# Graph edge aggregation with node MLP, then top-two mixture of experts

A Trainium2 kernel in Tile, and a series of changes to it. Each change is traced through the code, then its result is given.

Edges, 800 to each of 125 partitions, are loaded in chunks into `sc` tiles; VectorE scans form running sums and maxima per destination node, TensorE counts edges per node from one-hot tiles, and `carry` joins the chunks. GpSimd then gathers each node's last scan row, which is joined with a carry row and stored in `agg_d`, and a branch recomputes the sums and maxima if the destinations are not sorted. A loop over groups of four node tiles normalizes, runs the node MLP on TensorE and picks two experts; the rows are scattered to expert blocks, run through block matmuls, gathered back, normalized and stored. Dependences between engines and DMAs are tracked by Tile, and a pool's slots are reused only after their last use. All SBUF pools open at one time share its space, where each tile is rounded up to 32 bytes per partition; the Trainium skill, page "SBUF — State Buffer", gives about 208 KiB usable per partition, counted here as 212,992 bytes; the build's own count is slightly lower.

## The reference

~~~python
import numpy as np
import jax
import jax.numpy as jnp
def _softmax(x, axis=-1):
    return jax.nn.softmax(x, axis=axis)
def _gelu(x):
    return jax.nn.gelu(x, approximate=True)
def _silu(x):
    return jax.nn.silu(x)
def _sigmoid(x):
    return jax.nn.sigmoid(x)
def _layernorm(x, axis=-1, eps=1e-05):
    m = jnp.mean(x, axis=axis, keepdims=True)
    v = jnp.var(x, axis=axis, keepdims=True)
    return (x - m) / jnp.sqrt(v + eps)
def _scatter_add(tgt, idx, src, axis=0):
    return tgt.at[idx].add(src)
def _segment_sum(src, seg, n):
    return jax.ops.segment_sum(src, seg, n)
kernel_name = 'mk_gnn_ffn_d1_gnn_r8_071fa7'
def setup_inputs(seed: int=0):
    np.random.seed(seed)
    _w = jnp.asarray
    def _rec_inputs():
        import jax
        import jax.numpy as jnp
        _gk = jax.random.key(seed)
        x = -0.0003713 + 1 * jax.random.normal(jax.random.fold_in(_gk, 1), (6250, 256), jnp.float32)
        src = jax.random.randint(jax.random.fold_in(_gk, 2), (100000,), 0, 6250, jnp.int32)
        dst = jnp.minimum((6250 * jax.random.uniform(jax.random.fold_in(_gk, 3), (100000,)) ** 2.0).astype(jnp.int32), 49999)
        _o = jnp.argsort(dst, stable=True)
        src = src[_o]
        dst = dst[_o]
        edge_attr_96 = -4.21973e-05 + 0.999841 * jax.random.normal(jax.random.fold_in(_gk, 12), (100000, 96), jnp.float32)
        return (x, src, dst, edge_attr_96)
    x, src, dst, edge_attr_96 = _rec_inputs()
    def _L0_gnn_setup():
        import jax, jax.numpy as jnp
        import numpy as np
        N_NODES = 6250
        N_EDGES = 100000
        EDGE_F = 96
        NODE_F = 256
        GLOB_F = 64
        HIDDEN = 1024
        N_GRAPHS = 8
        MLP_IN = NODE_F + 3 * EDGE_F + GLOB_F
        key = jax.random.key(seed)
        ks = jax.random.split(key, 9)
        x = jax.random.normal(ks[0], (N_NODES, NODE_F), dtype=jnp.float32)
        edge_attr = jax.random.normal(ks[1], (N_EDGES, EDGE_F), dtype=jnp.float32)
        u = jax.random.normal(ks[2], (N_GRAPHS, GLOB_F), dtype=jnp.float32)
        W1 = jax.random.normal(ks[3], (MLP_IN, HIDDEN), dtype=jnp.float32) * (1.0 / np.sqrt(MLP_IN))
        b1 = jax.random.normal(ks[4], (HIDDEN,), dtype=jnp.float32) * 0.01
        W2 = jax.random.normal(ks[5], (HIDDEN, NODE_F), dtype=jnp.float32) * (1.0 / np.sqrt(HIDDEN))
        b2 = jax.random.normal(ks[6], (NODE_F,), dtype=jnp.float32) * 0.01
        edge_index = jax.random.randint(ks[7], (2, N_EDGES), 0, N_NODES, dtype=jnp.int64 if jax.config.jax_enable_x64 else jnp.int32)
        batch = jnp.sort(jax.random.randint(ks[8], (N_NODES,), 0, N_GRAPHS, dtype=jnp.int32))
        return {'x': x, 'edge_attr': edge_attr, 'u': u, 'W1': W1, 'b1': b1, 'W2': W2, 'b2': b2, 'edge_index': edge_index, 'batch': batch}
    _L0_gnn_all = _L0_gnn_setup()
    _L0_gnn_in = {k: v for k, v in _L0_gnn_all.items() if k in ('u', 'W1', 'b1', 'W2', 'b2')}
    del _L0_gnn_all
    def _L0_ffn_setup():
        import jax, jax.numpy as jnp
        import numpy as np
        B, S, H, F, E, K = (8, 512, 256, 512, 16, 2)
        EPS = 1e-05
        key = jax.random.key(seed)
        ks = jax.random.split(key, 9)
        sc = 0.02
        return {'x': jax.random.normal(ks[0], (B, S, H), dtype=jnp.float32), 'gate_w': jax.random.normal(ks[1], (H, E), dtype=jnp.float32) * sc, 'gate_b': jnp.zeros((E,), dtype=jnp.float32), 'w1': jax.random.normal(ks[2], (E, H, F), dtype=jnp.float32) * sc, 'b1': jnp.zeros((E, F), dtype=jnp.float32), 'w2': jax.random.normal(ks[3], (E, F, H), dtype=jnp.float32) * sc, 'b2': jnp.zeros((E, H), dtype=jnp.float32), 'gamma': jnp.ones((H,), dtype=jnp.float32), 'beta': jnp.zeros((H,), dtype=jnp.float32)}
    _L0_ffn_all = _L0_ffn_setup()
    _L0_ffn_in = {k: v for k, v in _L0_ffn_all.items() if k in ('gate_w', 'gate_b', 'w1', 'b1', 'w2', 'b2', 'gamma', 'beta')}
    del _L0_ffn_all
    return {'x': x, 'src': src, 'dst': dst, 'edge_attr_96': edge_attr_96, 'L0_gnn_u': _L0_gnn_in['u'], 'L0_gnn_W1': _L0_gnn_in['W1'], 'L0_gnn_b1': _L0_gnn_in['b1'], 'L0_gnn_W2': _L0_gnn_in['W2'], 'L0_gnn_b2': _L0_gnn_in['b2'], 'L0_ffn_gate_w': _L0_ffn_in['gate_w'], 'L0_ffn_gate_b': _L0_ffn_in['gate_b'], 'L0_ffn_w1': _L0_ffn_in['w1'], 'L0_ffn_b1': _L0_ffn_in['b1'], 'L0_ffn_w2': _L0_ffn_in['w2'], 'L0_ffn_b2': _L0_ffn_in['b2'], 'L0_ffn_gamma': _L0_ffn_in['gamma'], 'L0_ffn_beta': _L0_ffn_in['beta']}
def reference(x, src, dst, edge_attr_96, L0_gnn_u, L0_gnn_W1, L0_gnn_b1, L0_gnn_W2, L0_gnn_b2, L0_ffn_gate_w, L0_ffn_gate_b, L0_ffn_w1, L0_ffn_b1, L0_ffn_w2, L0_ffn_b2, L0_ffn_gamma, L0_ffn_beta):
    import jax
    import jax.numpy as jnp
    def _L0_gnn_ref(x, edge_attr, u, W1, b1, W2, b2, edge_index, batch):
        import jax, jax.numpy as jnp
        import numpy as np
        N_NODES = 6250
        N_EDGES = 100000
        EDGE_F = 96
        NODE_F = 256
        GLOB_F = 64
        HIDDEN = 1024
        N_GRAPHS = 8
        MLP_IN = NODE_F + 3 * EDGE_F + GLOB_F
        col = edge_index[1]
        n = x.shape[0]
        out1 = jax.ops.segment_sum(edge_attr, col, num_segments=n)
        cnt = jax.ops.segment_sum(jnp.ones((edge_attr.shape[0], 1), edge_attr.dtype), col, num_segments=n)
        out2 = jax.ops.segment_max(edge_attr, col, num_segments=n)
        out2 = jnp.where(cnt > 0, out2, jnp.zeros_like(out2))
        out3 = out1 / jnp.maximum(cnt, 1.0)
        h = jnp.concatenate([x, out1, out2, out3, u[batch]], axis=1)
        h = jax.nn.relu(h @ W1 + b1) @ W2 + b2
        return h + x
    def _L0_ffn_ref(x, gate_w, gate_b, w1, b1, w2, b2, gamma, beta):
        import jax, jax.numpy as jnp
        import numpy as np
        B, S, H, F, E, K = (8, 512, 256, 512, 16, 2)
        EPS = 1e-05
        gate_logits = x @ gate_w + gate_b
        topk_vals, topk_idx = jax.lax.top_k(gate_logits, K)
        topk_w = jax.nn.softmax(topk_vals, axis=-1)
        h = jax.nn.relu(jnp.einsum('bsh,ehf->bsef', x, w1) + b1)
        expert_out = jnp.einsum('bsef,efh->bseh', h, w2) + b2
        sel = jnp.take_along_axis(expert_out, topk_idx[:, :, :, None], axis=2)
        moe = jnp.sum(topk_w[..., None] * sel, axis=2)
        y = x + moe
        mu = jnp.mean(y, axis=-1, keepdims=True)
        var = jnp.var(y, axis=-1, keepdims=True)
        return (y - mu) / jnp.sqrt(var + EPS) * gamma + beta
    edge_index = jnp.stack([src, dst])
    batch0 = jnp.zeros((6250,), jnp.int32)
    x = x + _L0_gnn_ref(_layernorm(x, axis=-1), edge_attr_96, L0_gnn_u, L0_gnn_W1, L0_gnn_b1, L0_gnn_W2, L0_gnn_b2, edge_index, batch0)
    x = x + _L0_ffn_ref(_layernorm(x, axis=-1)[None], L0_ffn_gate_w, L0_ffn_gate_b, L0_ffn_w1, L0_ffn_b1, L0_ffn_w2, L0_ffn_b2, L0_ffn_gamma, L0_ffn_beta)[0]
    return x
~~~

## The kernel

This version passes the check below.

~~~python
from contextlib import ExitStack
import concourse.bass as bass
import concourse.tile as tile
from concourse import mybir
from concourse.bass import IndirectOffsetOnAxis, ds
from concourse.masks import make_identity
from concourse._compat import with_exitstack
F32 = mybir.dt.float32
BF16 = mybir.dt.bfloat16
I32 = mybir.dt.int32
U32 = mybir.dt.uint32
AF = mybir.ActivationFunctionType
OP = mybir.AluOpType
AX = mybir.AxisListType
PSUM = bass.MemoryType.PSUM
DRAM = bass.MemoryType.DRAM
P = 125
LO = 64
GS = 4
FS = 5
BLK = 128
BIG = 3.4028234663852886e38
EPS = 1e-05
@with_exitstack
def kernel_body(
    ctx: ExitStack,
    tc: tile.TileContext,
    x: bass.AP,
    dst: bass.AP,
    edge: bass.AP,
    u: bass.AP,
    w1: bass.AP,
    b1: bass.AP,
    w2: bass.AP,
    b2: bass.AP,
    gate_w: bass.AP,
    gate_b: bass.AP,
    wpack: bass.AP,
    eb2: bass.AP,
    gamma: bass.AP,
    beta: bass.AP,
    out: bass.AP,
):
    nc = tc.nc
    N, D = x.shape
    E, EF = edge.shape
    GF = u.shape[1]
    HID = w1.shape[1]
    NE = gate_w.shape[1]
    NT = N // P
    EJ = E // P
    DC = D // 128
    HC = HID // 128
    FF = 512
    FC = FF // 128
    W2O = DC * FF
    B1O = W2O + FC * D
    WROW = B1O + FC
    HI = -(-N // LO)
    CH = next(c for c in (80, 50, 40, 20, 10, 5, 1) if EJ % c == 0)
    NB = (2 * N - NE) // BLK + NE
    assert N == NT * P and E == EJ * P and HI <= 128 and NT <= 128 and NT % FS == 0
    assert wpack.shape[1] == WROW and D == DC * 128 and GF <= 128 and EF <= 128
    dram = ctx.enter_context(tc.tile_pool(name="dram", bufs=1, space=DRAM))
    scan_d = dram.tile([E, 2 * EF], F32, name="scan_d")
    carry_d = dram.tile([P, 2 * EF], F32, name="carry_d")
    rp_d = dram.tile([1, 1 + HI * LO], F32, name="rp_d")
    agg_d = dram.tile([N, 2 * EF], F32, name="agg_d")
    xg_d = dram.tile([NB * BLK, D], F32, name="xg_d")
    yg_d = dram.tile([NB * BLK, D], F32, name="yg_d")
    const = ctx.enter_context(tc.tile_pool(name="const", bufs=1))
    ident = const.tile([128, 128], F32, name="ident")
    make_identity(nc, ident)
    ones = const.tile([128, 128], F32, name="ones")
    nc.gpsimd.memset(ones, 1.0)
    row_i = const.tile([128, 128], F32, name="row_i")
    nc.gpsimd.iota(row_i, pattern=[[1, 128]], base=0, channel_multiplier=0,
                   allow_small_or_imprecise_dtypes=True)
    part_i = const.tile([128, 1], F32, name="part_i")
    nc.gpsimd.iota(part_i, pattern=[[0, 1]], base=0, channel_multiplier=1,
                   allow_small_or_imprecise_dtypes=True)
    before = const.tile([128, 128], F32, name="before")
    nc.vector.tensor_scalar(before, row_i, part_i, None, op0=OP.is_gt)
    meta = ctx.enter_context(tc.tile_pool(name="meta", bufs=1))
    ne_n = meta.tile([P, NT], F32, name="ne_n")
    rc_n = meta.tile([P, NT], F32, name="rc_n")
    cross = meta.tile([P, NT], F32, name="cross")
    gate_m = meta.tile([P, NT], F32, name="gate_m")
    last_i = meta.tile([P, NT], I32, name="last_i")
    prev_i = meta.tile([P, NT], I32, name="prev_i")
    unsorted = meta.tile([1, 1], I32, name="unsorted")
    with tc.tile_pool(name="e1", bufs=1) as e1, tc.tile_pool(name="oh", bufs=2) as ohp, \
            tc.tile_pool(name="sc", bufs=2) as scp, tc.tile_pool(name="cr", bufs=2) as crp, \
            tc.tile_pool(name="eps", bufs=1, space=PSUM) as eps:
        di = e1.tile([P, EJ], I32, name="di")
        dp = e1.tile([P, EJ], I32, name="dp")
        nc.sync.dma_start(di, dst.rearrange("(p j) -> p j", j=EJ))
        nc.vector.memset(dp[0:1, 0:1], -1)
        nc.scalar.dma_start(dp[0:1, 1:EJ], dst[0:EJ - 1].rearrange("(a j) -> a j", a=1))
        nc.scalar.dma_start(dp[1:P, :], dst[EJ - 1:E - 1].rearrange("(p j) -> p j", j=EJ))
        edge_v = edge.rearrange("(p j) f -> p j f", j=EJ)
        scan_v = scan_d.rearrange("(p j) f -> p j f", j=EJ)
        def load_edges(c):
            t = scp.tile([P, CH, 2 * EF], F32, name="sc")
            nc.sync.dma_start(t[:, :, 0:EF], edge_v[:, c * CH:(c + 1) * CH, :])
            return t
        keep = e1.tile([P, EJ], F32, name="keep")
        bar = e1.tile([P, EJ], F32, name="bar")
        viol = e1.tile([P, EJ], F32, name="viol")
        nc.vector.tensor_tensor(keep, di, dp, op=OP.is_equal)
        nc.vector.tensor_scalar(bar, keep, 2.0, -1.0, op0=OP.mult, op1=OP.add)
        nc.vector.tensor_scalar(bar, bar, BIG, None, op0=OP.mult)
        red = e1.tile([P, 2], F32, name="red")
        nc.vector.tensor_tensor(viol, dp, di, op=OP.is_gt)
        nc.vector.tensor_reduce(red[:, 0:1], viol, AX.X, OP.max)
        nc.vector.tensor_reduce(red[:, 1:2], keep, AX.X, OP.min)
        ps_v = eps.tile([1, 1], F32, name="ps_v")
        nc.tensor.matmul(ps_v, red[:, 0:1], ones[:P, 0:1], start=True, stop=True)
        nc.vector.tensor_copy(unsorted, ps_v)
        hi_i = e1.tile([P, EJ], I32, name="hi_i")
        lo_i = e1.tile([P, EJ], I32, name="lo_i")
        hi_b = e1.tile([P, EJ], BF16, name="hi_b")
        lo_b = e1.tile([P, EJ], BF16, name="lo_b")
        nc.vector.tensor_scalar(hi_i, di, 6, None, op0=OP.arith_shift_right)
        nc.vector.tensor_scalar(lo_i, di, LO - 1, None, op0=OP.bitwise_and)
        nc.vector.tensor_copy(hi_b, hi_i)
        nc.vector.tensor_copy(lo_b, lo_i)
        row_b = e1.tile([P, 128], BF16, name="row_b")
        nc.vector.tensor_copy(row_b, row_i[:P])
        ps_c = eps.tile([HI, LO], F32, name="ps_c")
        JB = next(j for j in (20, 10, 5, 1) if CH % j == 0)
        def count(c):
            for j0 in range(c * CH, (c + 1) * CH, JB):
                oh = ohp.tile([P, JB, HI], BF16, name="oh")
                ol = ohp.tile([P, JB, LO], BF16, name="ol")
                for o, v, n in ((oh, hi_b, HI), (ol, lo_b, LO)):
                    nc.vector.tensor_tensor(o, v[:, j0:j0 + JB, None].to_broadcast([P, JB, n]),
                                            row_b[:, None, 0:n].to_broadcast([P, JB, n]), op=OP.is_equal)
                for j in range(JB):
                    nc.tensor.matmul(ps_c, oh[:, j, :], ol[:, j, :], start=(j0 + j == 0),
                                     stop=(j0 + j == EJ - 1))
        carry = None
        for c in range(EJ // CH):
            t = load_edges(c)
            count(c)
            s = slice(c * CH, (c + 1) * CH)
            nxt = crp.tile([P, 2 * EF], F32, name="carry")
            for f in range(EF):
                nc.vector.tensor_tensor_scan(
                    t[:, :, EF + f], bar[:, s], t[:, :, f],
                    -BIG if carry is None else carry[:, EF + f:EF + f + 1], op0=OP.min, op1=OP.max)
                nc.vector.tensor_tensor_scan(
                    t[:, :, f], keep[:, s], t[:, :, f],
                    0.0 if carry is None else carry[:, f:f + 1], op0=OP.mult, op1=OP.add)
            nc.vector.tensor_copy(nxt, t[:, CH - 1, :])
            nc.scalar.dma_start(scan_v[:, s, :], t)
            carry = nxt
        kb = eps.tile([EF, P], F32, name="kb")
        nc.tensor.transpose(kb, red[:, 1:2].to_broadcast([P, EF]), ident[:P, :P])
        kp = e1.tile([EF, 2, P], F32, name="kp")
        nc.vector.tensor_copy(kp[:, 0, :], kb)
        nc.vector.tensor_scalar(kp[:, 1, :], kb, 2.0, -1.0, op0=OP.mult, op1=OP.add)
        nc.vector.tensor_scalar(kp[:, 1, :], kp[:, 1, :], BIG, None, op0=OP.mult)
        tl = eps.tile([EF, 2, P], F32, name="tl")
        st = e1.tile([EF, 2, P], F32, name="st")
        for h in range(2):
            nc.tensor.transpose(tl[:, h, :], carry[:, h * EF:(h + 1) * EF], ident[:P, :P])
        nc.vector.tensor_tensor_scan(st[:, 0, :], kp[:, 0, :], tl[:, 0, :], 0.0, op0=OP.mult, op1=OP.add)
        nc.vector.tensor_tensor_scan(st[:, 1, :], kp[:, 1, :], tl[:, 1, :], -BIG, op0=OP.min, op1=OP.max)
        sb = eps.tile([P, 2 * EF], F32, name="sb")
        for h in range(2):
            nc.tensor.transpose(sb[:, h * EF:(h + 1) * EF], st[:, h, :], ident[:EF, :EF])
        ct = e1.tile([P, 2 * EF], F32, name="ct")
        nc.scalar.copy(ct, sb)
        nc.scalar.dma_start(carry_d, ct)
        cnt = e1.tile([HI, LO], F32, name="cnt")
        rp = e1.tile([HI, LO], F32, name="rp")
        nc.scalar.copy(cnt, ps_c)
        nc.vector.tensor_tensor_scan(rp, ones[:HI, :LO], cnt, 0.0, op0=OP.mult, op1=OP.add)
        ps_r = eps.tile([HI, 1], F32, name="ps_r")
        nc.tensor.matmul(ps_r, before[:HI, :HI], rp[:, LO - 1:LO], start=True, stop=True)
        off = e1.tile([HI, 1], F32, name="off")
        nc.vector.tensor_copy(off, ps_r)
        nc.vector.tensor_scalar(rp, rp, off, None, op0=OP.add)
        zero1 = e1.tile([1, 1], F32, name="zero1")
        nc.vector.memset(zero1, 0.0)
        nc.scalar.dma_start(rp_d[:, 0:1], zero1)
        nc.scalar.dma_start(rp_d[0, 1:1 + HI * LO].rearrange("(h l) -> h l", l=LO), rp)
        rows = e1.tile([NT, P + 1], F32, name="rows")
        nc.sync.dma_start(rows, bass.AP(tensor=rp_d.tensor, offset=rp_d.offset, ap=[[P, NT], [1, P + 1]]))
        tm = e1.tile([NT, 4, P], F32, name="tm")
        nc.vector.tensor_copy(tm[:, 0, :], rows[:, 0:P])
        nc.vector.tensor_scalar(tm[:, 1, :], rows[:, 1:P + 1], -1.0, 0.0, op0=OP.add, op1=OP.max)
        nc.vector.tensor_tensor(tm[:, 3, :], rows[:, 1:P + 1], rows[:, 0:P], op=OP.subtract)
        nc.vector.tensor_scalar(tm[:, 2, :], tm[:, 3, :], 1.0, None, op0=OP.min)
        nc.vector.tensor_scalar(tm[:, 3, :], tm[:, 3, :], 1.0, None, op0=OP.max)
        nc.vector.reciprocal(tm[:, 3, :], tm[:, 3, :])
        ps_m = eps.tile([P, 4, NT], F32, name="ps_m")
        for i in range(4):
            nc.tensor.transpose(ps_m[:, i, :], tm[:, i, :], ident[:NT, :NT])
        sl = e1.tile([P, 2, NT], F32, name="sl")
        nc.vector.tensor_copy(sl, ps_m[:, 0:2, :])
        nc.vector.tensor_copy(ne_n, ps_m[:, 2, :])
        nc.vector.tensor_copy(rc_n, ps_m[:, 3, :])
        nc.vector.tensor_copy(last_i, sl[:, 1, :])
        bound = e1.tile([P, P - 1], F32, name="bound")
        nc.gpsimd.iota(bound, pattern=[[EJ, P - 1]], base=EJ, channel_multiplier=0,
                       allow_small_or_imprecise_dtypes=True)
        pe = e1.tile([P, NT], F32, name="pe")
        TB = next(b for b in (10, 5, 1) if NT % b == 0)
        for t0 in range(0, NT, TB):
            cmp = ohp.tile([P, TB, P - 1], F32, name="cmp", bufs=1)
            nc.vector.tensor_tensor(cmp, sl[:, 1, t0:t0 + TB, None].to_broadcast([P, TB, P - 1]),
                                    bound[:, None, :].to_broadcast([P, TB, P - 1]), op=OP.is_ge)
            nc.vector.tensor_reduce(pe[:, t0:t0 + TB], cmp, AX.X, OP.add)
        pb = e1.tile([P, NT], F32, name="pb")
        nc.vector.tensor_scalar(pb, pe, -1.0, 0.0, op0=OP.add, op1=OP.max)
        nc.vector.tensor_copy(prev_i, pb)
        nc.vector.tensor_scalar(pe, pe, float(EJ), None, op0=OP.mult)
        nc.vector.tensor_tensor(cross, pe, sl[:, 0, :], op=OP.is_gt)
        nc.vector.tensor_scalar(gate_m, cross, 2.0, -1.0, op0=OP.mult, op1=OP.add)
        nc.vector.tensor_scalar(gate_m, gate_m, BIG, None, op0=OP.mult)
    wgt = ctx.enter_context(tc.tile_pool(name="wgt", bufs=1))
    w1x = wgt.tile([128, DC, HID], F32, name="w1x")
    w1a = wgt.tile([EF, 3, HID], F32, name="w1a")
    w1u = wgt.tile([GF, HID], F32, name="w1u")
    w2s = wgt.tile([128, HC, D], F32, name="w2s")
    b1c = wgt.tile([128, HC], F32, name="b1c")
    u0 = wgt.tile([GF, 1], F32, name="u0")
    gws = wgt.tile([128, DC, NE], F32, name="gws")
    gbs = wgt.tile([P, NE], F32, name="gbs")
    b2b = wgt.tile([P, D], F32, name="b2b")
    gmb = wgt.tile([P, D], F32, name="gmb")
    btb = wgt.tile([P, D], F32, name="btb")
    eb2s = wgt.tile([NE, D], F32, name="eb2s")
    nc.sync.dma_start(w1x, w1[0:D].rearrange("(k p) h -> p k h", p=128))
    nc.sync.dma_start(w1a, w1[D:D + 3 * EF].rearrange("(k p) h -> p k h", p=EF))
    nc.sync.dma_start(w1u, w1[D + 3 * EF:D + 3 * EF + GF])
    nc.sync.dma_start(w2s, w2.rearrange("(k p) d -> p k d", p=128))
    nc.sync.dma_start(b1c, b1.rearrange("(k p) -> p k", p=128))
    nc.sync.dma_start(u0, u[0:1].rearrange("a g -> g a"))
    nc.sync.dma_start(gws, gate_w.rearrange("(k p) e -> p k e", p=128))
    nc.sync.dma_start(eb2s, eb2)
    for t, src in ((gbs, gate_b), (b2b, b2), (gmb, gamma), (btb, beta)):
        nc.sync.dma_start(t, bass.AP(tensor=src.tensor, offset=src.offset,
                                     ap=[[0, P], [1, src.shape[0]]]))
    with tc.tile_pool(name="ga", bufs=6) as ga:
        for t in range(NT):
            g = ga.tile([P, 2 * EF], F32, name="g")
            cg = ga.tile([P, 2 * EF], F32, name="cg")
            nc.gpsimd.indirect_dma_start(out=g, out_offset=None, in_=scan_d[:, :],
                                         in_offset=IndirectOffsetOnAxis(ap=last_i[:, t:t + 1], axis=0))
            nc.gpsimd.indirect_dma_start(out=cg, out_offset=None, in_=carry_d[:, :],
                                         in_offset=IndirectOffsetOnAxis(ap=prev_i[:, t:t + 1], axis=0))
            nc.vector.scalar_tensor_tensor(g[:, 0:EF], cg[:, 0:EF], cross[:, t:t + 1], g[:, 0:EF],
                                           op0=OP.mult, op1=OP.add)
            nc.vector.scalar_tensor_tensor(g[:, EF:], cg[:, EF:], gate_m[:, t:t + 1], g[:, EF:],
                                           op0=OP.min, op1=OP.max)
            nc.sync.dma_start(agg_d[t * P:(t + 1) * P, :], g)
    with tc.If(nc.values_load(unsorted[0:1, 0:1]) != 0):
        with tc.tile_pool(name="ua", bufs=1) as ua, tc.tile_pool(name="ub", bufs=2) as ub, \
                tc.tile_pool(name="ups", bufs=2, space=PSUM) as ups:
            acc = ua.tile([EF, 2, N], F32, name="acc")
            nc.vector.memset(acc[:, 0], 0.0)
            nc.vector.memset(acc[:, 1], -BIG)
            dst_v = dst.rearrange("(a b) -> a b", b=P)
            with tc.For_i(0, EJ, 1) as i:
                et = ub.tile([P, EF], F32, name="et")
                dt_ = ub.tile([1, P], I32, name="dt_")
                nc.sync.dma_start(et, edge[ds(i * P, P), :])
                nc.sync.dma_start(dt_, dst_v[ds(i, 1), :])
                pt = ups.tile([EF, P], F32, name="pt")
                nc.tensor.transpose(pt, et, ident[:P, :P])
                for j in range(P):
                    v = nc.vector.value_load(dt_[0:1, j:j + 1], min_val=0, max_val=N - 1)
                    for h, op in ((0, OP.add), (1, OP.max)):
                        nc.vector.tensor_tensor(acc[:, h, ds(v, 1)], acc[:, h, ds(v, 1)], pt[:, j:j + 1], op=op)
            for t in range(NT):
                po = ups.tile([P, 2 * EF], F32, name="po")
                ob = ub.tile([P, 2 * EF], F32, name="ob")
                for h in range(2):
                    nc.tensor.transpose(po[:, h * EF:(h + 1) * EF], acc[:, h, t * P:(t + 1) * P], ident[:EF, :EF])
                nc.scalar.copy(ob, po)
                nc.sync.dma_start(agg_d[t * P:(t + 1) * P, :], ob)
    res = ctx.enter_context(tc.tile_pool(name="res", bufs=1))
    X1 = res.tile([P, NT, D], F32, name="X1")
    X2 = res.tile([P, NT, D], F32, name="X2")
    V8 = res.tile([P, NT, 8], F32, name="V8")
    I8 = res.tile([P, NT, 8], U32, name="I8")
    eps_t = const.tile([P, 1], F32, name="eps_t")
    nc.vector.memset(eps_t, EPS)
    def norm(pool, outs, ins, tag):
        n = len(ins)
        mv = pool.tile([P, n, 2], F32, name="mv" + tag)
        for i, a in enumerate(ins):
            bs = pool.tile([P, 6], F32, name="bs" + tag)
            nc.vector.bn_stats(bs, a)
            nc.vector.bn_aggr(mv[:, i, :], bs)
        rs = pool.tile([P, n], F32, name="rs" + tag)
        nc.scalar.activation(rs, mv[:, :, 1], AF.Sqrt, bias=eps_t)
        nc.vector.reciprocal(rs, rs)
        for i, (o, a) in enumerate(zip(outs, ins)):
            nc.vector.tensor_scalar(o, a, mv[:, i, 0:1], rs[:, i:i + 1], op0=OP.subtract, op1=OP.mult)
    with tc.tile_pool(name="ld", bufs=2) as ld, tc.tile_pool(name="wk", bufs=2) as wk, \
            tc.tile_pool(name="ht", bufs=HC + 2) as htp, tc.tile_pool(name="gt", bufs=2) as gtp, \
            tc.tile_pool(name="sm", bufs=4) as sm, \
            tc.tile_pool(name="pT", bufs=3, space=PSUM) as pTp, tc.tile_pool(name="pH", bufs=2, space=PSUM) as pHp, \
            tc.tile_pool(name="pO", bufs=2, space=PSUM) as pOp, tc.tile_pool(name="pG", bufs=1, space=PSUM) as pGp:
        c1 = gtp.tile([128, HC], F32, name="c1", bufs=1)
        ps_u = pGp.tile([128, HC], F32, name="pg")
        for m in range(HC):
            nc.tensor.matmul(ps_u[:, m:m + 1], w1u[:, m * 128:(m + 1) * 128], u0, start=True, stop=True)
        nc.vector.tensor_add(c1, ps_u, b1c)
        zrow = gtp.tile([128, D], F32, name="zrow", bufs=1)
        nc.gpsimd.memset(zrow, 0.0)
        nc.gpsimd.dma_start(xg_d.rearrange("(b p) d -> p b d", p=128),
                            zrow[:, None, :].to_broadcast([128, NB, D]))
        for t0 in range(0, NT, GS):
            n = min(GS, NT - t0)
            r0, r1 = t0 * P, (t0 + n) * P
            xt, xn = X1[:, t0:t0 + n, :], X2[:, t0:t0 + n, :]
            at = ld.tile([P, GS, 2 * EF], F32, name="at")
            nc.sync.dma_start(xt, x[r0:r1].rearrange("(i p) d -> p i d", p=P))
            nc.sync.dma_start(at[:, :n], agg_d[r0:r1, :].rearrange("(i p) d -> p i d", p=P))
            norm(sm, [xn[:, i, :] for i in range(n)], [xt[:, i, :] for i in range(n)], "a")
            a3 = wk.tile([P, GS, 3 * EF], F32, name="a3", bufs=1)
            nc.gpsimd.tensor_tensor(a3[:, :n, 0:2 * EF], at[:, :n],
                                    ne_n[:, t0:t0 + n, None].to_broadcast([P, n, 2 * EF]), op=OP.mult)
            nc.gpsimd.tensor_tensor(a3[:, :n, 2 * EF:], a3[:, :n, 0:EF],
                                    rc_n[:, t0:t0 + n, None].to_broadcast([P, n, EF]), op=OP.mult)
            nc.gpsimd.tensor_tensor(xt, xt, b2b[:, None, :].to_broadcast([P, n, D]), op=OP.add)
            nc.gpsimd.tensor_tensor(xt, xt, xn, op=OP.add)
            inT = wk.tile([128, DC + 3, GS * P], F32, name="inT")
            for k in range(DC + 3):
                rows_k = 128 if k < DC else EF
                pT = pTp.tile([128, GS * P], F32, name="pT")
                for i in range(n):
                    src = xn[:, i, k * 128:(k + 1) * 128] if k < DC else a3[:, i, (k - DC) * EF:(k - DC + 1) * EF]
                    nc.tensor.transpose(pT[:rows_k, i * P:(i + 1) * P], src, ident[:P, :P])
                if k % 2:
                    nc.scalar.copy(inT[:rows_k, k, :n * P], pT[:rows_k, :n * P])
                else:
                    nc.vector.tensor_copy(inT[:rows_k, k, :n * P], pT[:rows_k, :n * P])
            hT = []
            for m in range(HC):
                pH = pHp.tile([128, GS * P], F32, name="pH")
                ms = slice(m * 128, (m + 1) * 128)
                for k in range(DC + 3):
                    if k < DC:
                        nc.tensor.matmul(pH[:, :n * P], w1x[:, k, ms], inT[:, k, :n * P], start=(k == 0), stop=False)
                    else:
                        nc.tensor.matmul(pH[:, :n * P], w1a[:, k - DC, ms], inT[:EF, k, :n * P], start=False,
                                         stop=(k == DC + 2))
                h = htp.tile([128, GS * P], F32, name="hT")
                nc.scalar.activation(h[:, :n * P], pH[:, :n * P], AF.Relu, bias=c1[:, m:m + 1])
                hT.append(h)
            for i in range(n):
                pO = pOp.tile([P, D], F32, name="pO")
                for m in range(HC):
                    nc.tensor.matmul(pO, hT[m][:, i * P:(i + 1) * P], w2s[:, m, :], start=(m == 0), stop=(m == HC - 1))
                nc.vector.tensor_add(xt[:, i, :], pO, xt[:, i, :])
            norm(sm, [xn[:, i, :] for i in range(n)], [xt[:, i, :] for i in range(n)], "b")
            for i in range(n):
                t = t0 + i
                pG = pGp.tile([128, DC, P], F32, name="pg")
                for k in range(DC):
                    nc.tensor.transpose(pG[:, k, :], xn[:, i, k * 128:(k + 1) * 128], ident[:P, :P])
                gT = gtp.tile([128, DC, P], F32, name="gT")
                nc.scalar.copy(gT, pG)
                pL = pOp.tile([P, D], F32, name="pO")
                for k in range(DC):
                    nc.tensor.matmul(pL[:, :NE], gT[:, k, :], gws[:, k, :], start=(k == 0), stop=(k == DC - 1))
                lg = gtp.tile([P, NE], F32, name="lg")
                nc.vector.tensor_add(lg, pL[:, :NE], gbs)
                nc.vector.max(V8[:, t, :], lg)
                nc.vector.max_index(I8[:, t, :], V8[:, t, :], lg)
            nc.gpsimd.tensor_tensor(xt, xt, btb[:, None, :].to_broadcast([P, n, D]), op=OP.add)
    wts = res.tile([P, 2, NT], F32, name="wts")
    pos_i = res.tile([P, 2, NT], I32, name="pos_i")
    widx = res.tile([128, NB], I32, name="widx")
    ohe = res.tile([NE, NB], F32, name="ohe")
    with tc.tile_pool(name="rt", bufs=1) as rt, tc.tile_pool(name="rps", bufs=1, space=PSUM) as rps:
        dv = rt.tile([P, NT], F32, name="dv")
        nc.vector.tensor_sub(dv, V8[:, :, 1], V8[:, :, 0])
        nc.scalar.activation(dv, dv, AF.Exp)
        nc.vector.tensor_scalar(wts[:, 0, :], dv, 1.0, None, op0=OP.add)
        nc.vector.reciprocal(wts[:, 0, :], wts[:, 0, :])
        nc.vector.tensor_mul(wts[:, 1, :], wts[:, 0, :], dv)
        i2 = rt.tile([P, 2, NT], F32, name="i2")
        mk = rt.tile([P, 2, NT, NE], F32, name="mk")
        for k in range(2):
            nc.vector.tensor_copy(i2[:, k, :], I8[:, :, k])
            nc.vector.tensor_tensor(mk[:, k], i2[:, k, :, None].to_broadcast([P, NT, NE]),
                                    row_i[:P, None, 0:NE].to_broadcast([P, NT, NE]), op=OP.is_equal)
        mm = rt.tile([P, NT, NE], F32, name="mm")
        nc.vector.tensor_add(mm, mk[:, 0], mk[:, 1])
        rank = rt.tile([P, NT, NE], F32, name="rank")
        tot = rt.tile([128, NT, NE], F32, name="tot")
        TS = 512 // NE
        for a in range(0, NT, TS):
            z = min(NT, a + TS)
            pr = rps.tile([P, TS, NE], F32, name="pr")
            pt = rps.tile([128, TS, NE], F32, name="pt")
            nc.tensor.matmul(pr[:, :z - a], before[:P, :P], mm[:, a:z], start=True, stop=True)
            nc.tensor.matmul(pt[:, :z - a], ones[:P, :], mm[:, a:z], start=True, stop=True)
            nc.vector.tensor_copy(rank[:, a:z], pr[:, :z - a])
            nc.scalar.copy(tot[:, a:z], pt[:, :z - a])
        run = rt.tile([128, NT, NE], F32, name="run")
        for e in range(NE):
            nc.vector.tensor_tensor_scan(run[:, :, e], ones[:, :NT], tot[:, :, e], 0.0, op0=OP.mult, op1=OP.add)
        nbi = rt.tile([128, NE], I32, name="nbi")
        nbf = rt.tile([128, NE], F32, name="nbf")
        cum = rt.tile([128, NE], F32, name="cum")
        base = rt.tile([128, NE], F32, name="base")
        nc.vector.tensor_scalar(nbi, run[:, NT - 1, :], float(BLK - 1), None, op0=OP.add)
        nc.vector.tensor_scalar(nbi, nbi, 7, None, op0=OP.arith_shift_right)
        nc.vector.tensor_copy(nbf, nbi)
        nc.vector.tensor_tensor_scan(cum, ones[:, :NE], nbf, 0.0, op0=OP.mult, op1=OP.add)
        nc.vector.tensor_sub(base, cum, nbf)
        nc.vector.tensor_scalar(base, base, float(BLK), None, op0=OP.mult)
        nc.vector.tensor_sub(run, run, tot)
        nc.vector.tensor_add(rank, rank, run[:P])
        nc.vector.tensor_tensor(rank, rank, base[:P, None, :].to_broadcast([P, NT, NE]), op=OP.add)
        posf = rt.tile([P, 2, NT], F32, name="posf")
        for k in range(2):
            nc.vector.tensor_mul(mk[:, k], mk[:, k], rank)
            nc.vector.tensor_reduce(posf[:, k, :], mk[:, k], AX.X, OP.add)
        nc.vector.tensor_copy(pos_i, posf)
        blk = rt.tile([128, NB], F32, name="blk")
        nc.gpsimd.iota(blk, pattern=[[1, NB]], base=0, channel_multiplier=0, allow_small_or_imprecise_dtypes=True)
        ge = rt.tile([128, NB, NE], F32, name="ge")
        nc.vector.tensor_tensor(ge, blk[:, :, None].to_broadcast([128, NB, NE]),
                                cum[:, None, :].to_broadcast([128, NB, NE]), op=OP.is_ge)
        eb = rt.tile([128, NB], F32, name="eb")
        nc.vector.tensor_reduce(eb, ge, AX.X, OP.add)
        nc.vector.tensor_scalar(eb, eb, float(NE - 1), None, op0=OP.min)
        nc.vector.tensor_scalar(widx, eb, 128.0, part_i, op0=OP.mult, op1=OP.add)
        nc.vector.tensor_scalar(ohe, eb[:NE], part_i[:NE], None, op0=OP.is_equal)
    for t in range(NT):
        for k in range(2):
            s = nc.gpsimd.indirect_dma_start(out=xg_d[:, :],
                                             out_offset=IndirectOffsetOnAxis(ap=pos_i[:, k, t:t + 1], axis=0),
                                             in_=X2[:, t, :], in_offset=None)
            tc.declare_no_dep(s.ins, group="rows", reason="each row has a place of its own")
            tc.add_to_no_dep_group("rows", s.ins)
    with tc.tile_pool(name="wp", bufs=4) as wpp, tc.tile_pool(name="xg", bufs=6) as xgp, \
            tc.tile_pool(name="bk", bufs=3) as bk, \
            tc.tile_pool(name="pX", bufs=2, space=PSUM) as pXp, tc.tile_pool(name="pB", bufs=2, space=PSUM) as pBp, \
            tc.tile_pool(name="pY", bufs=2, space=PSUM) as pYp:
        for b in range(NB):
            wt = wpp.tile([128, WROW], F32, name="wt")
            nc.gpsimd.indirect_dma_start(out=wt, out_offset=None, in_=wpack,
                                         in_offset=IndirectOffsetOnAxis(ap=widx[:, b:b + 1], axis=0))
            xb = xgp.tile([BLK, D], F32, name="xb")
            nc.sync.dma_start(xb, xg_d[b * BLK:(b + 1) * BLK, :])
            pX = pXp.tile([128, DC, BLK], F32, name="pX")
            for k in range(DC):
                nc.tensor.transpose(pX[:, k, :], xb[:, k * 128:(k + 1) * 128], ident)
            xT = bk.tile([128, DC, BLK], F32, name="xT")
            nc.vector.tensor_copy(xT, pX)
            pB = pBp.tile([128, FC, BLK], F32, name="pB")
            hb = bk.tile([128, FC, BLK], F32, name="hb")
            for m in range(FC):
                for k in range(DC):
                    nc.tensor.matmul(pB[:, m, :], wt[:, k * FF + m * 128:k * FF + (m + 1) * 128], xT[:, k, :],
                                     start=(k == 0), stop=(k == DC - 1))
                bias = wt[:, B1O + m:B1O + m + 1]
                if m % 2:
                    nc.vector.tensor_scalar(hb[:, m, :], pB[:, m, :], bias, 0.0, op0=OP.add, op1=OP.max)
                else:
                    nc.scalar.activation(hb[:, m, :], pB[:, m, :], AF.Relu, bias=bias)
            pY = pYp.tile([BLK, D], F32, name="pY")
            nc.tensor.matmul(pY, ohe[:, b:b + 1].to_broadcast([NE, BLK]), eb2s, start=True, stop=False)
            for m in range(FC):
                nc.tensor.matmul(pY, hb[:, m, :], wt[:, W2O + m * D:W2O + (m + 1) * D], start=False,
                                 stop=(m == FC - 1))
            yb = bk.tile([BLK, D], F32, name="yb")
            nc.vector.tensor_copy(yb, pY)
            nc.scalar.dma_start(yg_d[b * BLK:(b + 1) * BLK, :], yb)
    with tc.tile_pool(name="yl", bufs=3 * FS) as yl, tc.tile_pool(name="ft", bufs=2) as ft, \
            tc.tile_pool(name="fm", bufs=FS + 2) as fm:
        for t0 in range(0, NT, FS):
            y = ft.tile([P, FS, D], F32, name="y")
            for i in range(FS):
                t = t0 + i
                ys = []
                for k in range(2):
                    yk = yl.tile([P, D], F32, name="yk")
                    nc.gpsimd.indirect_dma_start(out=yk, out_offset=None, in_=yg_d[:, :],
                                                 in_offset=IndirectOffsetOnAxis(ap=pos_i[:, k, t:t + 1], axis=0))
                    ys.append(yk)
                nc.vector.scalar_tensor_tensor(y[:, i, :], ys[0], wts[:, 0, t:t + 1], X2[:, t, :],
                                               op0=OP.mult, op1=OP.add)
                nc.vector.scalar_tensor_tensor(y[:, i, :], ys[1], wts[:, 1, t:t + 1], y[:, i, :],
                                               op0=OP.mult, op1=OP.add)
            o = ft.tile([P, FS, D], F32, name="o")
            norm(fm, [o[:, i, :] for i in range(FS)], [y[:, i, :] for i in range(FS)], "c")
            nc.vector.tensor_tensor(o, o, gmb[:, None, :].to_broadcast([P, FS, D]), op=OP.mult)
            nc.vector.tensor_add(o, o, X1[:, t0:t0 + FS, :])
            nc.sync.dma_start(out[t0 * P:(t0 + FS) * P].rearrange("(i p) d -> p i d", p=P), o)
def kernel(x, src, dst, edge_attr_96, L0_gnn_u, L0_gnn_W1, L0_gnn_b1, L0_gnn_W2, L0_gnn_b2,
           L0_ffn_gate_w, L0_ffn_gate_b, L0_ffn_w1, L0_ffn_b1, L0_ffn_w2, L0_ffn_b2,
           L0_ffn_gamma, L0_ffn_beta):
    import numpy as _np
    import concourse.bacc as _bacc
    import concourse.tile as _tile
    from concourse import mybir as _mybir
    from concourse.bass_utils import run_bass_kernel_spmd as _run
    def by_partition(a):
        e, r, n = a.shape
        return a.reshape(e, r // 128, 128, n).transpose(0, 2, 1, 3).reshape(e, 128, -1)
    ew1, eb1, ew2 = (_np.asarray(a) for a in (L0_ffn_w1, L0_ffn_b1, L0_ffn_w2))
    wpack = _np.concatenate([by_partition(ew1), by_partition(ew2), by_partition(eb1[:, :, None])], axis=2)
    wpack = wpack.reshape(-1, wpack.shape[2])
    given = {
        "x": x, "dst": dst, "edge": edge_attr_96, "u": L0_gnn_u, "w1": L0_gnn_W1, "b1": L0_gnn_b1,
        "w2": L0_gnn_W2, "b2": L0_gnn_b2, "gate_w": L0_ffn_gate_w, "gate_b": L0_ffn_gate_b,
        "wpack": wpack, "eb2": L0_ffn_b2, "gamma": L0_ffn_gamma, "beta": L0_ffn_beta,
    }
    nc = _bacc.Bacc("TRN2", target_bir_lowering=False, num_devices=1)
    arrays, args = {}, []
    for name, a in given.items():
        a = _np.ascontiguousarray(a)
        arrays[f"in_{name}_dram"] = a
        args.append(nc.dram_tensor(f"in_{name}_dram", a.shape, _mybir.dt.from_np(a.dtype), kind="ExternalInput").ap())
    args.append(nc.dram_tensor("out_0_dram", _np.shape(x), _mybir.dt.float32, kind="ExternalOutput").ap())
    with _tile.TileContext(nc) as tc:
        kernel_body(tc, *args)
    r = _run(nc, [arrays], core_ids=[0])
    return r.results[0]["out_0_dram"]
~~~

## The check

Each version is built for the chip and then run in the instruction-level simulator with its race detector on. The run must end, and the outputs must be finite and agree with the reference within bounds. A version can fail by a data race (a PSUM bank conflict among them), a semaphore race, a deadlock, NaN or inf, wrong values, a read of memory that it has not written, or a refusal by the build. The simulator fills memory that was never written with NaN and refuses most reads of bytes that still belong to an earlier tile. Tile gives a tile its slot at its first write; tiles of one tag take their slots in the order in which the code first writes them, while other ready work may be reordered; a deadlock over slots is found when the kernel is built.

## Change 1, to the kernel above

~~~diff
--- before.py
+++ after.py
@@ -57,7 +57,7 @@
     B1O = W2O + FC * D
     WROW = B1O + FC
     HI = -(-N // LO)
-    CH = next(c for c in (80, 50, 40, 20, 10, 5, 1) if EJ % c == 0)
+    CH = next(c for c in (50, 25, 10, 5, 1) if EJ % c == 0)
     NB = (2 * N - NE) // BLK + NE
     assert N == NT * P and E == EJ * P and HI <= 128 and NT <= 128 and NT % FS == 0
     assert wpack.shape[1] == WROW and D == DC * 128 and GF <= 128 and EF <= 128
~~~

The list from which `CH` is taken becomes 50, 25, 10, 5, 1, so the edges are scanned in chunks of another length. Two things are to be checked: whether `carry` brings the running sum and maximum across every chunk boundary, and whether the `JB` blocks of `count` cover each edge once, with `start` and `stop` on the first and last matmul into `ps_c`.

`EJ` is 100000 / 125 = 800, so `CH` becomes 50 and there are 16 chunks. The scans of a chunk start from `carry[:, EF + f:EF + f + 1]` and `carry[:, f:f + 1]`, filled in the preceding chunk by `nc.vector.tensor_copy(nxt, t[:, CH - 1, :])`. `keep` and `bar` are computed over all 800 columns, so a chunk's first column continues or resets like any other. `cr` has two slots: `nxt` takes the slot from two chunks back, whose readers were the preceding chunk's scans. The state crosses all 15 boundaries.

`JB` is the first of 20, 10, 5, 1 that divides 50, which is 10. Each `count` runs five blocks inside its chunk, 800 matmuls in all; `start` is true only at column 0 and `stop` only at 790 + 9 = 799. `ps_c` has its own bank among the seven tiles of `eps`, and the Trainium skill, page "PSUM — Partial Sum Buffer", states that a first matmul clears bits only in its own bank. Every edge is counted once.

Verdict: it passes the check.

Result: the version passed the check.

## Change 2, on top of change 1

~~~diff
--- before.py
+++ after.py
@@ -81,6 +81,30 @@
                    allow_small_or_imprecise_dtypes=True)
     before = const.tile([128, 128], F32, name="before")
     nc.vector.tensor_scalar(before, row_i, part_i, None, op0=OP.is_gt)
+    w1x = const.tile([128, DC, HID], F32, name="w1x")
+    w1a = const.tile([EF, 3, HID], F32, name="w1a")
+    w1u = const.tile([GF, HID], F32, name="w1u")
+    w2s = const.tile([128, HC, D], F32, name="w2s")
+    b1c = const.tile([128, HC], F32, name="b1c")
+    u0 = const.tile([GF, 1], F32, name="u0")
+    gws = const.tile([128, DC, NE], F32, name="gws")
+    gbs = const.tile([P, NE], F32, name="gbs")
+    b2b = const.tile([P, D], F32, name="b2b")
+    gmb = const.tile([P, D], F32, name="gmb")
+    btb = const.tile([P, D], F32, name="btb")
+    eb2s = const.tile([NE, D], F32, name="eb2s")
+    def load_weights():
+        nc.sync.dma_start(w1x, w1[0:D].rearrange("(k p) h -> p k h", p=128))
+        nc.sync.dma_start(w1a, w1[D:D + 3 * EF].rearrange("(k p) h -> p k h", p=EF))
+        nc.sync.dma_start(w1u, w1[D + 3 * EF:D + 3 * EF + GF])
+        nc.sync.dma_start(w2s, w2.rearrange("(k p) d -> p k d", p=128))
+        nc.sync.dma_start(b1c, b1.rearrange("(k p) -> p k", p=128))
+        nc.sync.dma_start(u0, u[0:1].rearrange("a g -> g a"))
+        nc.sync.dma_start(gws, gate_w.rearrange("(k p) e -> p k e", p=128))
+        nc.sync.dma_start(eb2s, eb2)
+        for t, src in ((gbs, gate_b), (b2b, b2), (gmb, gamma), (btb, beta)):
+            nc.sync.dma_start(t, bass.AP(tensor=src.tensor, offset=src.offset,
+                                         ap=[[0, P], [1, src.shape[0]]]))
     meta = ctx.enter_context(tc.tile_pool(name="meta", bufs=1))
     ne_n = meta.tile([P, NT], F32, name="ne_n")
     rc_n = meta.tile([P, NT], F32, name="rc_n")
@@ -90,7 +114,7 @@
     prev_i = meta.tile([P, NT], I32, name="prev_i")
     unsorted = meta.tile([1, 1], I32, name="unsorted")
     with tc.tile_pool(name="e1", bufs=1) as e1, tc.tile_pool(name="oh", bufs=2) as ohp, \
-            tc.tile_pool(name="sc", bufs=2) as scp, tc.tile_pool(name="cr", bufs=2) as crp, \
+            tc.tile_pool(name="sc", bufs=3) as scp, tc.tile_pool(name="cr", bufs=2) as crp, \
             tc.tile_pool(name="eps", bufs=1, space=PSUM) as eps:
         di = e1.tile([P, EJ], I32, name="di")
         dp = e1.tile([P, EJ], I32, name="dp")
@@ -128,7 +152,7 @@
         row_b = e1.tile([P, 128], BF16, name="row_b")
         nc.vector.tensor_copy(row_b, row_i[:P])
         ps_c = eps.tile([HI, LO], F32, name="ps_c")
-        JB = next(j for j in (20, 10, 5, 1) if CH % j == 0)
+        JB = next(j for j in (25, 10, 5, 1) if CH % j == 0)
         def count(c):
             for j0 in range(c * CH, (c + 1) * CH, JB):
                 oh = ohp.tile([P, JB, HI], BF16, name="oh")
@@ -142,6 +166,8 @@
         carry = None
         for c in range(EJ // CH):
             t = load_edges(c)
+            if c == 1:
+                load_weights()
             count(c)
             s = slice(c * CH, (c + 1) * CH)
             nxt = crp.tile([P, 2 * EF], F32, name="carry")
@@ -155,6 +181,8 @@
             nc.vector.tensor_copy(nxt, t[:, CH - 1, :])
             nc.scalar.dma_start(scan_v[:, s, :], t)
             carry = nxt
+        if EJ // CH == 1:
+            load_weights()
         kb = eps.tile([EF, P], F32, name="kb")
         nc.tensor.transpose(kb, red[:, 1:2].to_broadcast([P, EF]), ident[:P, :P])
         kp = e1.tile([EF, 2, P], F32, name="kp")
@@ -220,30 +248,6 @@
         nc.vector.tensor_tensor(cross, pe, sl[:, 0, :], op=OP.is_gt)
         nc.vector.tensor_scalar(gate_m, cross, 2.0, -1.0, op0=OP.mult, op1=OP.add)
         nc.vector.tensor_scalar(gate_m, gate_m, BIG, None, op0=OP.mult)
-    wgt = ctx.enter_context(tc.tile_pool(name="wgt", bufs=1))
-    w1x = wgt.tile([128, DC, HID], F32, name="w1x")
-    w1a = wgt.tile([EF, 3, HID], F32, name="w1a")
-    w1u = wgt.tile([GF, HID], F32, name="w1u")
-    w2s = wgt.tile([128, HC, D], F32, name="w2s")
-    b1c = wgt.tile([128, HC], F32, name="b1c")
-    u0 = wgt.tile([GF, 1], F32, name="u0")
-    gws = wgt.tile([128, DC, NE], F32, name="gws")
-    gbs = wgt.tile([P, NE], F32, name="gbs")
-    b2b = wgt.tile([P, D], F32, name="b2b")
-    gmb = wgt.tile([P, D], F32, name="gmb")
-    btb = wgt.tile([P, D], F32, name="btb")
-    eb2s = wgt.tile([NE, D], F32, name="eb2s")
-    nc.sync.dma_start(w1x, w1[0:D].rearrange("(k p) h -> p k h", p=128))
-    nc.sync.dma_start(w1a, w1[D:D + 3 * EF].rearrange("(k p) h -> p k h", p=EF))
-    nc.sync.dma_start(w1u, w1[D + 3 * EF:D + 3 * EF + GF])
-    nc.sync.dma_start(w2s, w2.rearrange("(k p) d -> p k d", p=128))
-    nc.sync.dma_start(b1c, b1.rearrange("(k p) -> p k", p=128))
-    nc.sync.dma_start(u0, u[0:1].rearrange("a g -> g a"))
-    nc.sync.dma_start(gws, gate_w.rearrange("(k p) e -> p k e", p=128))
-    nc.sync.dma_start(eb2s, eb2)
-    for t, src in ((gbs, gate_b), (b2b, b2), (gmb, gamma), (btb, beta)):
-        nc.sync.dma_start(t, bass.AP(tensor=src.tensor, offset=src.offset,
-                                     ap=[[0, P], [1, src.shape[0]]]))
     with tc.tile_pool(name="ga", bufs=6) as ga:
         for t in range(NT):
             g = ga.tile([P, 2 * EF], F32, name="g")
~~~

The weight tiles move from `wgt` to `const` and are loaded by `load_weights` during the edge scan, `sc` gets three buffers, and `JB` may be 25. Two things are to be checked: whether the weights fit in SBUF beside `e1`, `oh` and the three `sc` slots, and whether `load_weights` is called once, ahead of every read of the weights.

`const` holds 2,112 bytes of small tiles and 37,120 of weights; `meta` takes 1,376 and `e1` 33,184. With `CH` = 50, `JB` is 25, so `oh` needs 2 × 4,928 + 2 × 3,200 + 4,960 = 21,216. That leaves 117,984 of 212,992 bytes. `sc` takes 3 × 38,400 = 115,200, and `cr` takes 1,536 of the 2,784 that remain. The edge phase fits, and in the node loop the weights cost what they cost in `wgt`.

`EJ // CH` is 16, so `if c == 1` holds once and the call under `if EJ // CH == 1` is not made. The `t` inside `load_weights` is local to it, so the `sc` tile named `t` in the chunk loop survives the call. The first weight reader is the matmul of `w1u` and `u0`, traced after the edge phase; it and the later readers wait for the loads. Each weight has its own slot in `const`, which stays open to the end. `count` still covers 800 columns, two blocks of 25 per chunk.

Verdict: it passes the check.

Result: the version passed the check.

## Change 3, on top of change 2

~~~diff
--- before.py
+++ after.py
@@ -237,7 +237,7 @@
         pe = e1.tile([P, NT], F32, name="pe")
         TB = next(b for b in (10, 5, 1) if NT % b == 0)
         for t0 in range(0, NT, TB):
-            cmp = ohp.tile([P, TB, P - 1], F32, name="cmp", bufs=1)
+            cmp = ohp.tile([P, TB, P - 1], F32, name="cmp")
             nc.vector.tensor_tensor(cmp, sl[:, 1, t0:t0 + TB, None].to_broadcast([P, TB, P - 1]),
                                     bound[:, None, :].to_broadcast([P, TB, P - 1]), op=OP.is_ge)
             nc.vector.tensor_reduce(pe[:, t0:t0 + TB], cmp, AX.X, OP.add)
@@ -322,18 +322,19 @@
         for t0 in range(0, NT, GS):
             n = min(GS, NT - t0)
             r0, r1 = t0 * P, (t0 + n) * P
-            xt, xn = X1[:, t0:t0 + n, :], X2[:, t0:t0 + n, :]
+            xt = ld.tile([P, GS, D], F32, name="xt")
             at = ld.tile([P, GS, 2 * EF], F32, name="at")
-            nc.sync.dma_start(xt, x[r0:r1].rearrange("(i p) d -> p i d", p=P))
+            nc.sync.dma_start(xt[:, :n], x[r0:r1].rearrange("(i p) d -> p i d", p=P))
             nc.sync.dma_start(at[:, :n], agg_d[r0:r1, :].rearrange("(i p) d -> p i d", p=P))
+            xn = wk.tile([P, GS, D], F32, name="xn", bufs=1)
             norm(sm, [xn[:, i, :] for i in range(n)], [xt[:, i, :] for i in range(n)], "a")
             a3 = wk.tile([P, GS, 3 * EF], F32, name="a3", bufs=1)
             nc.gpsimd.tensor_tensor(a3[:, :n, 0:2 * EF], at[:, :n],
                                     ne_n[:, t0:t0 + n, None].to_broadcast([P, n, 2 * EF]), op=OP.mult)
             nc.gpsimd.tensor_tensor(a3[:, :n, 2 * EF:], a3[:, :n, 0:EF],
                                     rc_n[:, t0:t0 + n, None].to_broadcast([P, n, EF]), op=OP.mult)
-            nc.gpsimd.tensor_tensor(xt, xt, b2b[:, None, :].to_broadcast([P, n, D]), op=OP.add)
-            nc.gpsimd.tensor_tensor(xt, xt, xn, op=OP.add)
+            nc.gpsimd.tensor_tensor(xt[:, :n], xt[:, :n], b2b[:, None, :].to_broadcast([P, n, D]), op=OP.add)
+            nc.gpsimd.tensor_tensor(xt[:, :n], xt[:, :n], xn[:, :n], op=OP.add)
             inT = wk.tile([128, DC + 3, GS * P], F32, name="inT")
             for k in range(DC + 3):
                 rows_k = 128 if k < DC else EF
@@ -362,13 +363,13 @@
                 pO = pOp.tile([P, D], F32, name="pO")
                 for m in range(HC):
                     nc.tensor.matmul(pO, hT[m][:, i * P:(i + 1) * P], w2s[:, m, :], start=(m == 0), stop=(m == HC - 1))
-                nc.vector.tensor_add(xt[:, i, :], pO, xt[:, i, :])
-            norm(sm, [xn[:, i, :] for i in range(n)], [xt[:, i, :] for i in range(n)], "b")
+                nc.vector.tensor_add(X1[:, t0 + i, :], pO, xt[:, i, :])
+            norm(sm, [X2[:, t0 + i, :] for i in range(n)], [X1[:, t0 + i, :] for i in range(n)], "b")
             for i in range(n):
                 t = t0 + i
                 pG = pGp.tile([128, DC, P], F32, name="pg")
                 for k in range(DC):
-                    nc.tensor.transpose(pG[:, k, :], xn[:, i, k * 128:(k + 1) * 128], ident[:P, :P])
+                    nc.tensor.transpose(pG[:, k, :], X2[:, t, k * 128:(k + 1) * 128], ident[:P, :P])
                 gT = gtp.tile([128, DC, P], F32, name="gT")
                 nc.scalar.copy(gT, pG)
                 pL = pOp.tile([P, D], F32, name="pO")
@@ -378,7 +379,8 @@
                 nc.vector.tensor_add(lg, pL[:, :NE], gbs)
                 nc.vector.max(V8[:, t, :], lg)
                 nc.vector.max_index(I8[:, t, :], V8[:, t, :], lg)
-            nc.gpsimd.tensor_tensor(xt, xt, btb[:, None, :].to_broadcast([P, n, D]), op=OP.add)
+            nc.gpsimd.tensor_tensor(X1[:, t0:t0 + n, :], X1[:, t0:t0 + n, :],
+                                    btb[:, None, :].to_broadcast([P, n, D]), op=OP.add)
     wts = res.tile([P, 2, NT], F32, name="wts")
     pos_i = res.tile([P, 2, NT], I32, name="pos_i")
     widx = res.tile([128, NB], I32, name="widx")
~~~

`cmp` takes its pool's two buffers, and the node loop works in new tiles `xt` and `xn`, writing `X1` and `X2` only from the residual addition on. Two things are to be checked: whether `cmp`, `xt` and `xn` fit in SBUF beside everything live with them, and whether each row read from `xt`, `xn`, `X1` and `X2` has been written, the short last group included.

`cmp` is 10 × 124 × 4 = 4,960 bytes, and without `bufs=1` it takes the pool's two buffers. The pool `oh` then needs 2 × 4,928 + 2 × 3,200 + 2 × 4,960 = 26,176. `const` with the weights has 39,232, `meta` 1,376 and `e1` 33,184. All are open when `sc` is placed; together they hold 99,968 and leave 113,024 of 212,992. Three `sc` tiles of 50 × 192 × 4 = 38,400 need 115,200, so `sc` lacks 2,176 bytes.

The node loop holds a second shortage. `const`, `meta` and `res` (107,392) leave 64,992; `ld` with `xt` takes 14,336, `wk` with `xn` 28,736 and `ht` 20,160. The remaining 1,760 cannot hold `gt`, which needs 3,232. `sc` stands earlier in the code, so it is met first.

The rows are in order: the DMA fills `xt[:, :n]`, `norm` fills `n` planes of `xn`, and planes `t0 + i` of `X1` and `X2` are written before they are read, with `n` = 2 last. The build stops at the pool `sc`.

Verdict: the build refuses it.

Result: the version was refused by the build.

~~~text
ValueError: Not enough space for pool "sc" with 112.5 kb per partition, max_allocated=0 in MemoryType.SB. There was 110.21875 kb per partition left
  Pool allocated at kernel.py:117
  line 534, in kernel: kernel_body(tc, *args)
~~~

## Change 4, on top of change 2

~~~diff
--- before.py
+++ after.py
@@ -57,7 +57,7 @@
     B1O = W2O + FC * D
     WROW = B1O + FC
     HI = -(-N // LO)
-    CH = next(c for c in (50, 25, 10, 5, 1) if EJ % c == 0)
+    CH = next(c for c in (80, 50, 40, 20, 10, 5, 1) if EJ % c == 0)
     NB = (2 * N - NE) // BLK + NE
     assert N == NT * P and E == EJ * P and HI <= 128 and NT <= 128 and NT % FS == 0
     assert wpack.shape[1] == WROW and D == DC * 128 and GF <= 128 and EF <= 128
~~~

The list from which `CH` is taken becomes 80, 50, 40, 20, 10, 5, 1, while `sc` keeps three buffers and the weights stay in `const`. Two things are to be checked: whether the `JB` chosen for this `CH` lets `count` cover each edge once, and whether three `sc` slots of this length fit in SBUF beside `const`, `e1` and `oh`.

`EJ` is 800 and 80 divides it, so `CH` is 80 and there are 10 chunks. `JB` is taken from 25, 10, 5, 1; 25 leaves a remainder of 5 in 80, so 10 is chosen. `count` runs eight blocks in each chunk, 80 blocks and 800 matmuls in all, with `start` at column 0 and `stop` at 799. Each edge is counted once, and `load_weights` is still called once, at `c == 1`.

An `sc` tile is `[P, CH, 2 * EF]` in fp32, now 80 × 192 × 4 = 61,440 bytes per partition, and three buffers need 184,320. Four SBUF pools are open before it. `const` holds 2,112 bytes of small tiles and 37,120 of weights, `meta` 1,376 and `e1` 33,184. At `JB` = 10, `oh` needs 2 × 1,984 + 2 × 1,280 + 4,960 = 11,488. Their sum is 85,280, which leaves 127,712 of the 212,992 usable bytes. `sc` is short by 56,608 bytes, so the build cannot place it.

Verdict: the build refuses it.

Result: the version was refused by the build.

~~~text
ValueError: Not enough space for pool "sc" with 180 kb per partition, max_allocated=0 in MemoryType.SB. There was 124.5625 kb per partition left
  Pool allocated at kernel.py:117
  line 532, in kernel: kernel_body(tc, *args)
~~~

## Change 5, to the kernel above

~~~diff
--- before.py
+++ after.py
@@ -90,7 +90,7 @@
     prev_i = meta.tile([P, NT], I32, name="prev_i")
     unsorted = meta.tile([1, 1], I32, name="unsorted")
     with tc.tile_pool(name="e1", bufs=1) as e1, tc.tile_pool(name="oh", bufs=2) as ohp, \
-            tc.tile_pool(name="sc", bufs=2) as scp, tc.tile_pool(name="cr", bufs=2) as crp, \
+            tc.tile_pool(name="sc", bufs=3) as scp, tc.tile_pool(name="cr", bufs=2) as crp, \
             tc.tile_pool(name="eps", bufs=1, space=PSUM) as eps:
         di = e1.tile([P, EJ], I32, name="di")
         dp = e1.tile([P, EJ], I32, name="dp")
@@ -128,7 +128,7 @@
         row_b = e1.tile([P, 128], BF16, name="row_b")
         nc.vector.tensor_copy(row_b, row_i[:P])
         ps_c = eps.tile([HI, LO], F32, name="ps_c")
-        JB = next(j for j in (20, 10, 5, 1) if CH % j == 0)
+        JB = next(j for j in (25, 10, 5, 1) if CH % j == 0)
         def count(c):
             for j0 in range(c * CH, (c + 1) * CH, JB):
                 oh = ohp.tile([P, JB, HI], BF16, name="oh")
~~~

The pool `sc` goes from two buffers to three, and the list from which `JB` is taken becomes 25, 10, 5, 1. Two things are to be checked: whether three `sc` tiles of `CH` edges fit in SBUF beside `e1`, `oh` and `cr`, and whether the `JB` chosen divides `CH`, so that `count` covers each edge once.

`CH` is 80, the first entry of its list that divides `EJ` = 800. An `sc` tile is `[P, CH, 2 * EF]` in fp32, 80 × 192 × 4 = 61,440 bytes per partition, and three buffers need 184,320. When `sc` is placed, `const` holds 2,112 bytes, `meta` 1,376 and `e1` 33,184, of which `di`, `dp`, `keep`, `bar`, `viol`, `hi_i` and `lo_i` make 22,400. `oh`, at the new `JB` of 10, needs 2 × 1,984 + 2 × 1,280 + 4,960 = 11,488. These sum to 48,160 and leave 164,832 of 212,992 bytes. `sc` lacks 19,488, before `cr` asks for its 1,536.

`JB` is in order: 25 does not divide 80 and 10 does. `count` then runs eight blocks per chunk that end with the chunk, 800 matmuls over ten chunks, with `start` at column 0 and `stop` at 799. The counting is sound, but SBUF cannot hold three chunks of this length beside the edge phase's other tiles, so the build stops at `sc`.

Verdict: the build refuses it.

Result: the version was refused by the build.

~~~text
ValueError: Not enough space for pool "sc" with 180 kb per partition, max_allocated=0 in MemoryType.SB. There was 160.8125 kb per partition left
  Pool allocated at kernel.py:93
  line 528, in kernel: kernel_body(tc, *args)
~~~

## Change 6, on top of change 2

~~~diff
--- before.py
+++ after.py
@@ -248,6 +248,30 @@
         nc.vector.tensor_tensor(cross, pe, sl[:, 0, :], op=OP.is_gt)
         nc.vector.tensor_scalar(gate_m, cross, 2.0, -1.0, op0=OP.mult, op1=OP.add)
         nc.vector.tensor_scalar(gate_m, gate_m, BIG, None, op0=OP.mult)
+    wgt = ctx.enter_context(tc.tile_pool(name="wgt", bufs=1))
+    w1x = wgt.tile([128, DC, HID], F32, name="w1x")
+    w1a = wgt.tile([EF, 3, HID], F32, name="w1a")
+    w1u = wgt.tile([GF, HID], F32, name="w1u")
+    w2s = wgt.tile([128, HC, D], F32, name="w2s")
+    b1c = wgt.tile([128, HC], F32, name="b1c")
+    u0 = wgt.tile([GF, 1], F32, name="u0")
+    gws = wgt.tile([128, DC, NE], F32, name="gws")
+    gbs = wgt.tile([P, NE], F32, name="gbs")
+    b2b = wgt.tile([P, D], F32, name="b2b")
+    gmb = wgt.tile([P, D], F32, name="gmb")
+    btb = wgt.tile([P, D], F32, name="btb")
+    eb2s = wgt.tile([NE, D], F32, name="eb2s")
+    nc.sync.dma_start(w1x, w1[0:D].rearrange("(k p) h -> p k h", p=128))
+    nc.sync.dma_start(w1a, w1[D:D + 3 * EF].rearrange("(k p) h -> p k h", p=EF))
+    nc.sync.dma_start(w1u, w1[D + 3 * EF:D + 3 * EF + GF])
+    nc.sync.dma_start(w2s, w2.rearrange("(k p) d -> p k d", p=128))
+    nc.sync.dma_start(b1c, b1.rearrange("(k p) -> p k", p=128))
+    nc.sync.dma_start(u0, u[0:1].rearrange("a g -> g a"))
+    nc.sync.dma_start(gws, gate_w.rearrange("(k p) e -> p k e", p=128))
+    nc.sync.dma_start(eb2s, eb2)
+    for t, src in ((gbs, gate_b), (b2b, b2), (gmb, gamma), (btb, beta)):
+        nc.sync.dma_start(t, bass.AP(tensor=src.tensor, offset=src.offset,
+                                     ap=[[0, P], [1, src.shape[0]]]))
     with tc.tile_pool(name="ga", bufs=6) as ga:
         for t in range(NT):
             g = ga.tile([P, 2 * EF], F32, name="g")
~~~

A second set of weight tiles is allocated in a pool `wgt` after the edge phase and loaded there, while the set in `const` and `load_weights` remain. Two things are to be checked: whether `load_weights` and the later matmuls each use tiles that are bound and written by then, and whether both sets fit in SBUF beside `res` and the node loop's pools.

`load_weights` looks up `w1x` and the other names when it is called, at `c == 1` inside the edge phase. At that moment they still name the `const` tiles, because the `wgt` lines that rebind them stand after the chunk loop. Every later matmul that reads `w1x` or another of these names uses the `wgt` tiles, which the DMAs below their allocation write. Each set is bound and written in time, though the `const` weights are then read by nothing.

`const` was entered on `ctx` and stays open, so its 37,120 bytes of weights remain reserved and `wgt` takes 37,120 more. In the node loop `const` has 39,232, `meta` 1,376, `wgt` 37,120 and `res` 107,392, of which `X1` and `X2` make 102,400. That is 185,120 of 212,992 bytes and leaves 27,872. `ld` takes 2 × 3,072 = 6,144, leaving 21,728. `wk` needs 4,608 for `a3` and 2 × 10,016 for `inT`, together 24,640. It lacks 2,912 bytes, so the build stops at `wk`.

Verdict: the build refuses it.

Result: the version was refused by the build.

~~~text
ValueError: Not enough space for pool "wk" with 24.0625 kb per partition, max_allocated=0 in MemoryType.SB. There was 21.0625 kb per partition left
  Pool allocated at kernel.py:332
  line 556, in kernel: kernel_body(tc, *args)
~~~
